# A change to a kernel

A Trainium2 kernel in Tile for eight cores. Each change is traced through the code before it is run; then its result is given, and at the end why.

## The reference

~~~python
import numpy as np
import jax
import jax.numpy as jnp
def _softmax(x, axis=-1):
    return jax.nn.softmax(x, axis=axis)
def _gelu(x):
    return jax.nn.gelu(x, approximate=True)
def _silu(x):
    return jax.nn.silu(x)
def _sigmoid(x):
    return jax.nn.sigmoid(x)
def _layernorm(x, axis=-1, eps=1e-05):
    m = jnp.mean(x, axis=axis, keepdims=True)
    v = jnp.var(x, axis=axis, keepdims=True)
    return (x - m) / jnp.sqrt(v + eps)
def _scatter_add(tgt, idx, src, axis=0):
    return tgt.at[idx].add(src)
def _segment_sum(src, seg, n):
    return jax.ops.segment_sum(src, seg, n)
kernel_name = 'mk_adj_ffn_d1_adj_r2_be54ae'
def setup_float32(seed: int=0):
    np.random.seed(seed)
    _w = jnp.asarray
    def _rec_inputs():
        import jax
        import jax.numpy as jnp
        _gk = jax.random.key(0)
        x = -0.000125 + 0.9999 * jax.random.normal(jax.random.fold_in(_gk, 1), (16, 512, 256), jnp.float32)
        _a = jax.random.bernoulli(jax.random.fold_in(_gk, 2), 0.015625, (512, 512))
        _a = jnp.logical_or(_a, jnp.swapaxes(_a, -1, -2))
        _a = jnp.logical_or(_a, jnp.eye(512, dtype=bool))
        _af = _a.astype(jnp.float32)
        adj = _af
        return (x, adj)
    x, adj = _rec_inputs()
    def _L0_gnn_setup():
        import jax, jax.numpy as jnp
        import numpy as np
        ALPHA = 0.2
        key = jax.random.key(0)
        k0, k1, k2, k3 = jax.random.split(key, 4)
        B, N, C, F = (64, 512, 256, 256)
        x = jax.random.normal(k0, (B, N, C), dtype=jnp.float32)
        W = jax.random.normal(k1, (C, F), dtype=jnp.float32) * (1.414 / np.sqrt(C + F))
        a = jax.random.normal(k2, (2 * F, 1), dtype=jnp.float32) * (1.414 / np.sqrt(2 * F + 1))
        beta = jnp.ones((1,), dtype=jnp.float32)
        mask = (jax.random.uniform(k3, (N, N)) < 0.3).astype(jnp.float32)
        return {'x': x, 'W': W, 'a': a, 'beta': beta, 'mask': mask}
    _L0_gnn_all = _L0_gnn_setup()
    _L0_gnn_in = {k: v for k, v in _L0_gnn_all.items() if k in ('W', 'a', 'beta')}
    del _L0_gnn_all
    def _L0_ffn_setup():
        import jax, jax.numpy as jnp
        import numpy as np
        B, S, D, DFF, E, K = (4, 1024, 256, 512, 8, 2)
        key = jax.random.key(0)
        ks = jax.random.split(key, 5)
        x = jax.random.normal(ks[0], (B, S, D), dtype=jnp.float32)
        Wg = jax.random.normal(ks[1], (D, E), dtype=jnp.float32) * 0.02
        bg = jnp.zeros((E,), dtype=jnp.float32)
        W1 = jax.random.normal(ks[2], (E, D, 2 * DFF), dtype=jnp.float32) * 0.02
        b1 = jnp.zeros((E, 2 * DFF), dtype=jnp.float32)
        W2 = jax.random.normal(ks[3], (E, DFF, D), dtype=jnp.float32) * 0.02
        b2 = jnp.zeros((E, D), dtype=jnp.float32)
        return {'x': x, 'Wg': Wg, 'bg': bg, 'W1': W1, 'b1': b1, 'W2': W2, 'b2': b2}
    _L0_ffn_all = _L0_ffn_setup()
    _L0_ffn_in = {k: v for k, v in _L0_ffn_all.items() if k in ('Wg', 'bg', 'W1', 'b1', 'W2', 'b2')}
    del _L0_ffn_all
    return {'x': x, 'adj': adj, 'L0_gnn_W': _L0_gnn_in['W'], 'L0_gnn_a': _L0_gnn_in['a'], 'L0_gnn_beta': _L0_gnn_in['beta'], 'L0_ffn_Wg': _L0_ffn_in['Wg'], 'L0_ffn_bg': _L0_ffn_in['bg'], 'L0_ffn_W1': _L0_ffn_in['W1'], 'L0_ffn_b1': _L0_ffn_in['b1'], 'L0_ffn_W2': _L0_ffn_in['W2'], 'L0_ffn_b2': _L0_ffn_in['b2']}
def reference_float32(x, adj, L0_gnn_W, L0_gnn_a, L0_gnn_beta, L0_ffn_Wg, L0_ffn_bg, L0_ffn_W1, L0_ffn_b1, L0_ffn_W2, L0_ffn_b2):
    import jax
    import jax.numpy as jnp
    def _L0_gnn_ref(x, W, a, beta, mask):
        import jax, jax.numpy as jnp
        import numpy as np
        ALPHA = 0.2
        F_ = W.shape[1]
        h = jnp.einsum('bnc,cf->bnf', x, W)
        a1, a2 = (a[:F_, 0], a[F_:, 0])
        s1 = jnp.einsum('bnf,f->bn', h, a1)
        s2 = jnp.einsum('bnf,f->bn', h, a2)
        e = jax.nn.leaky_relu(s1[:, :, None] + s2[:, None, :], negative_slope=ALPHA)
        e = e * mask[None, :, :]
        att = jax.nn.softmax(e, axis=2)
        h_prime = jnp.einsum('bij,bjf->bif', att, h)
        return jax.nn.elu(h_prime + beta * h)
    def _L0_ffn_ref(x, Wg, bg, W1, b1, W2, b2):
        import jax, jax.numpy as jnp
        import numpy as np
        B, S, D, DFF, E, K = (4, 1024, 256, 512, 8, 2)
        n_experts = W1.shape[0]
        logits = jnp.einsum('bsd,de->bse', x, Wg) + bg
        topk_vals, topk_idx = jax.lax.top_k(logits, K)
        topk_w = jax.nn.softmax(topk_vals, axis=-1)
        one_hot = jax.nn.one_hot(topk_idx, n_experts, dtype=x.dtype)
        weights_per_expert = jnp.einsum('bske,bsk->bse', one_hot, topk_w)
        h = jnp.einsum('bsd,edf->bsef', x, W1) + b1
        a, g = jnp.split(h, 2, axis=-1)
        act = jax.nn.silu(a) * g
        expert_out = jnp.einsum('bsef,efd->bsed', act, W2) + b2
        return jnp.einsum('bse,bsed->bsd', weights_per_expert, expert_out)
    x = x + _L0_gnn_ref(_layernorm(x, axis=-1), L0_gnn_W, L0_gnn_a, L0_gnn_beta, adj)
    x = x + _L0_ffn_ref(_layernorm(x, axis=-1), L0_ffn_Wg, L0_ffn_bg, L0_ffn_W1, L0_ffn_b1, L0_ffn_W2, L0_ffn_b2)
    return x
_drawn_inputs = setup_float32
def setup_float32(seed=0):
    import zlib
    import numpy as np
    out = dict(_drawn_inputs(seed))
    spreads = {'L0_ffn_bg': (0.0, 0.301), 'L0_ffn_b1': (0.0, 0.8), 'L0_ffn_b2': (0.0, 0.1)}
    factors = {'L0_ffn_W1': 3.885, 'L0_ffn_W2': 3.853}
    for name, (base, spread) in spreads.items():
        noise = np.random.default_rng([zlib.crc32(name.encode()), seed]).standard_normal(out[name].shape)
        drawn = base * np.exp(spread * noise) if base else spread * noise
        out[name] = jnp.asarray(drawn.astype(out[name].dtype))
    for name, factor in factors.items():
        out[name] = (out[name] * factor).astype(out[name].dtype)
    return out
def setup_inputs():
    return {k: jnp.asarray(v).astype(jnp.bfloat16) for k, v in setup_float32(0).items()}
def reference(**inputs):
    out = reference_float32(**{k: v.astype(jnp.float32) for k, v in inputs.items()})
    return jax.tree.map(lambda v: v.astype(jnp.bfloat16), out)
~~~

## The kernel

This version passes the check below.

~~~python
import concourse.bass as bass
import concourse.tile as tile
from concourse import mybir
from concourse.libnrt import PhysicalAddress, get_dma_mask_from_physical, logical_to_physical_core_id
from concourse.masks import make_identity
F32 = mybir.dt.float32
BF16 = mybir.dt.bfloat16
U32 = mybir.dt.uint32
I32 = mybir.dt.int32
ACT = mybir.ActivationFunctionType
ALU = mybir.AluOpType
ENG = mybir.EngineType
NB, T, P, D, E, DFF = 2, 4, 128, 256, 8, 512
N = T * P
NT = NB * T
def input_shard_spec():
    return {"x": (("core_a", "core_b", "hbm"), None, None)}
def chip_core(arm, rank):
    lg = arm.logical - arm.logical % 8 + rank
    return logical_to_physical_core_id(lg % 128, arm.node_id_4, trn_type="TRN2")
def kernel(tc: tile.TileContext, ins: dict, outs: list) -> None:
    nc = tc.nc
    out = outs[0]
    from contextlib import ExitStack
    with ExitStack() as st:
        const = st.enter_context(tc.sbuf_pool(name="const", bufs=1))
        work = st.enter_context(tc.sbuf_pool(name="work", bufs=2))
        small = st.enter_context(tc.sbuf_pool(name="small", bufs=4))
        ps = st.enter_context(tc.psum_pool(name="ps", bufs=4))
        ps2 = st.enter_context(tc.psum_pool(name="ps2", bufs=2))
        nc.scalar.preload_act_table_set("natural_log_exp_and_others")
        x_nat, adj = [], const.tile([P, T, N], BF16, name="adj")
        for b in range(NB):
            xt = const.tile([P, T, D], BF16, name=f"x{b}")
            nc.sync.dma_start(out=xt[:], in_=ins["x"][b].rearrange("(p t) c -> p t c", t=T))
            x_nat.append(xt)
            if b == 0:
                Wt = const.tile([P, 2, D], BF16, name="Wt")
                nc.scalar.dma_start(out=Wt[:], in_=ins["L0_gnn_W"].rearrange("(k p) f -> p k f", p=P))
                a_bc = const.tile([P, 2 * D], BF16, name="a_bc")
                nc.scalar.dma_start(out=a_bc[:], in_=ins["L0_gnn_a"].rearrange("f o -> (o f)").partition_broadcast(P))
                nc.sync.dma_start(out=adj[:], in_=ins["adj"].rearrange("(p t) j -> p t j", t=T))
        beta = const.tile([P, 1], BF16, name="beta")
        nc.scalar.dma_start(out=beta[:], in_=ins["L0_gnn_beta"][:].partition_broadcast(P))
        Wg = const.tile([P, 2, E], BF16, name="Wg")
        nc.scalar.dma_start(out=Wg[:], in_=ins["L0_ffn_Wg"].rearrange("(k p) e -> p k e", p=P))
        bg = const.tile([1, E], BF16, name="bg")
        nc.scalar.dma_start(out=bg[:], in_=ins["L0_ffn_bg"][:].unsqueeze(0))
        b1r = const.tile([E, 2 * DFF], BF16, name="b1r")
        nc.scalar.dma_start(out=b1r[:], in_=ins["L0_ffn_b1"][:, :])
        b2r = const.tile([E, D], BF16, name="b2r")
        nc.scalar.dma_start(out=b2r[:], in_=ins["L0_ffn_b2"][:, :])
        W1 = const.tile([P, E, 2, 2 * DFF], BF16, name="W1")
        W2 = const.tile([P, E, 4, D], BF16, name="W2")
        for e in range(E):
            nc.sync.dma_start(out=W1[:, e], in_=ins["L0_ffn_W1"][e].rearrange("(k p) f -> p k f", p=P))
            nc.sync.dma_start(out=W2[:, e], in_=ins["L0_ffn_W2"][e].rearrange("(k p) f -> p k f", p=P))
        idf = const.tile([P, P], F32, name="idf")
        make_identity(nc, idf[:])
        idb = const.tile([P, P], BF16, name="idb")
        nc.vector.tensor_copy(idb[:], idf[:])
        onesf = const.tile([P, P], F32, name="onesf")
        nc.vector.memset(onesf[:], 1.0)
        meanb = const.tile([P, P], BF16, name="meanb")
        nc.vector.memset(meanb[:], 1.0 / D)
        eps = const.tile([P, 1], F32, name="eps")
        nc.vector.memset(eps[:], 1e-5)
        iota8 = const.tile([P, T, E], F32, name="iota8")
        nc.gpsimd.iota(iota8[:], pattern=[[0, T], [1, E]], base=0, channel_multiplier=0, allow_small_or_imprecise_dtypes=True)
        Wgf = const.tile([P, 2, E], F32, name="Wgf")
        nc.vector.tensor_copy(Wgf[:], Wg[:])
        bgf = const.tile([1, E], F32, name="bgf")
        nc.vector.tensor_copy(bgf[:], bg[:])
        betaf = const.tile([P, 1], F32, name="betaf")
        nc.vector.tensor_copy(betaf[:], beta[:])
        cm = ps.tile([P, D], F32, name="cm", tag="ps")
        for k in range(2):
            nc.tensor.matmul(cm[:], lhsT=meanb[:], rhs=Wt[:, k], start=k == 0, stop=k == 1)
        Wc = const.tile([P, 2, D + 2], F32, name="Wc")
        Whi = const.tile([P, 2, D + 2], BF16, name="Whi")
        Wlo = const.tile([P, 2, D + 2], BF16, name="Wlo")
        junk = const.tile([P, D], F32, name="junk")
        for k in range(2):
            nc.vector.tensor_tensor(Wc[:, k, 0:D], Wt[:, k], cm[:], op=ALU.subtract)
            for v in range(2):
                nc.vector.tensor_tensor_reduce(
                    out=junk[:], in0=Wc[:, k, 0:D], in1=a_bc[:, v * D : (v + 1) * D], scale=1.0, scalar=0.0,
                    op0=ALU.mult, op1=ALU.add, accum_out=Wc[:, k, D + v : D + v + 1],
                )
        nc.vector.tensor_copy(Whi[:], Wc[:])
        nc.vector.tensor_tensor(Wlo[:], Wc[:], Whi[:], op=ALU.subtract)
        x1m = const.tile([P, NT, D], F32, name="x1m")
        xnT = const.tile([P, 2, NT, P], BF16, name="xnT")
        w8 = const.tile([P, NT, E], F32, name="w8")
        def rstd_of(mv, tag):
            l = small.tile([P, T], F32, name="lnv", tag="lnv" + tag)
            nc.scalar.activation(l[:], mv[:, :, 1], ACT.Ln, bias=eps[:])
            r = small.tile([P, T], F32, name="rstd", tag="rstd" + tag)
            nc.scalar.activation(r[:], l[:], ACT.Exp, scale=-0.5)
            return r
        for b in range(NB):
            xb = x_nat[b]
            mv = small.tile([P, T, 2], F32, name="mv")
            for t in range(T):
                bs = small.tile([P, 6], F32, name="bs")
                nc.vector.bn_stats(out=bs[:], in_=xb[:, t])
                nc.vector.bn_aggr(out=mv[:, t], in_=bs[:])
            rstd = rstd_of(mv, "1")
            brs = small.tile([P, T], F32, name="brs")
            nc.vector.tensor_scalar(brs[:], rstd[:], betaf[:, 0:1], None, op0=ALU.mult)
            xT = work.tile([P, 2, T, P], BF16, name="xT")
            pT = ps.tile([P, 2, T, P], BF16, name="pT", tag="ps")
            for k in range(2):
                for t in range(T):
                    nc.tensor.transpose(pT[:, k, t], xb[:, t, k * P : (k + 1) * P], idb[:])
            nc.vector.tensor_copy(xT[:], pT[:])
            hb = work.tile([P, T, D + 1], BF16, name="hb")
            nc.vector.memset(hb[:, :, D : D + 1], 1.0)
            bh = work.tile([P, T, D], F32, name="bh")
            s12 = small.tile([P, T, 2], F32, name="s12")
            for t in range(T):
                ph = ps.tile([P, D + 2], F32, name="ph", tag="ps")
                i = 0
                for Wx in (Whi, Wlo):
                    for k in range(2):
                        nc.tensor.matmul(ph[:], lhsT=xT[:, k, t], rhs=Wx[:, k], start=i == 0, stop=i == 3)
                        i += 1
                nc.vector.tensor_scalar(s12[:, t], ph[:, D : D + 2], rstd[:, t : t + 1], None, op0=ALU.mult)
                nc.scalar.activation(hb[:, t, 0:D], ph[:, 0:D], ACT.Copy, scale=rstd[:, t : t + 1])
                nc.scalar.activation(bh[:, t], ph[:, 0:D], ACT.Copy, scale=brs[:, t : t + 1])
            s2b = ps2.tile([P, T, P], F32, name="s2b", tag="s2b")
            for t in range(T):
                dg = work.tile([P, P], F32, name="dg")
                nc.vector.tensor_scalar(dg[:], idf[:], s12[:, t, 1:2], None, op0=ALU.mult)
                nc.tensor.matmul(s2b[:, t], lhsT=onesf[:], rhs=dg[:], start=True, stop=True)
            s2s = work.tile([P, T, P], F32, name="s2s")
            nc.scalar.activation(s2s[:], s2b[:], ACT.Copy)
            v = work.tile([P, T, D], F32, name="v")
            for t in range(T):
                u = work.tile([P, T, P], F32, name="u")
                nc.gpsimd.tensor_scalar(u[:], s2s[:], 1.0, s12[:, t, 0:1], op0=ALU.mult, op1=ALU.add)
                z = work.tile([P, T, P], F32, name="z")
                zx = small.tile([P, 1], F32, name="zx")
                nc.vector.tensor_tensor_reduce(
                    out=z[:], in0=u[:], in1=adj[:, t].rearrange("p (q c) -> p c q", c=T), scale=1.0, scalar=-3.0e38,
                    op0=ALU.mult, op1=ALU.max, accum_out=zx[:],
                )
                nz = small.tile([P, 1], F32, name="nz")
                nc.vector.tensor_scalar(nz[:], zx[:], -1.0, None, op0=ALU.mult)
                ng = small.tile([P, 1], F32, name="ng")
                nc.vector.scalar_tensor_tensor(ng[:], in0=nz[:], scalar=0.2, in1=nz[:], op0=ALU.mult, op1=ALU.min)
                E1 = work.tile([P, T, P], BF16, name="E1")
                nc.scalar.activation(E1[:], z[:], ACT.Exp, bias=ng[:])
                E2 = work.tile([P, T, P], BF16, name="E2")
                nc.scalar.activation(E2[:], z[:], ACT.Exp, bias=ng[:], scale=0.2)
                Eb = work.tile([P, T, P], BF16, name="Eb")
                nc.vector.tensor_tensor(Eb[:], E1[:], E2[:], op=ALU.max)
                pE = ps.tile([P, T, P], BF16, name="pE", tag="ps")
                for c in range(T):
                    nc.tensor.transpose(pE[:, c], Eb[:, c], idb[:])
                ET = work.tile([P, T, P], BF16, name="ET")
                nc.vector.tensor_copy(ET[:], pE[:])
                pH = ps2.tile([P, D + 1], F32, name="pH", tag="pH")
                for c in range(T):
                    nc.tensor.matmul(pH[:], lhsT=ET[:, c], rhs=hb[:, c], start=c == 0, stop=c == T - 1)
                ri = small.tile([P, 1], F32, name="ri")
                nc.vector.reciprocal(ri[:], pH[:, D : D + 1])
                nc.vector.scalar_tensor_tensor(v[:, t], in0=pH[:, 0:D], scalar=ri[:], in1=bh[:, t], op0=ALU.mult, op1=ALU.add)
            ex = work.tile([P, T, D], F32, name="ex")
            nc.scalar.activation(ex[:], v[:], ACT.Exp)
            r = work.tile([P, T, D], F32, name="r")
            nc.vector.scalar_tensor_tensor(r[:], in0=v[:], scalar=0.0, in1=xb[:], op0=ALU.max, op1=ALU.add)
            xs = x1m[:, b * T : (b + 1) * T]
            nc.vector.scalar_tensor_tensor(xs, in0=ex[:], scalar=1.0, in1=r[:], op0=ALU.min, op1=ALU.add)
            mv2 = small.tile([P, T, 2], F32, name="mv2")
            for t in range(T):
                bs = small.tile([P, 6], F32, name="bs2")
                nc.vector.bn_stats(out=bs[:], in_=x1m[:, b * T + t])
                nc.vector.bn_aggr(out=mv2[:, t], in_=bs[:])
            rstd2 = rstd_of(mv2, "2")
            plg = ps2.tile([P, T, E], F32, name="plg", tag="s2b")
            for t in range(T):
                xn = work.tile([P, D], F32, name="xn")
                nc.vector.tensor_scalar(
                    xn[:], x1m[:, b * T + t], mv2[:, t, 0:1], rstd2[:, t : t + 1], op0=ALU.subtract, op1=ALU.mult
                )
                pX = ps.tile([P, 2, P], F32, name="pX", tag="ps")
                for k in range(2):
                    nc.tensor.transpose(pX[:, k], xn[:, k * P : (k + 1) * P], idf[:])
                xf = work.tile([P, 2, P], F32, name="xf")
                nc.vector.tensor_copy(xf[:], pX[:])
                nc.scalar.activation(xnT[:, :, b * T + t], pX[:], ACT.Copy)
                for k in range(2):
                    nc.tensor.matmul(plg[:, t], lhsT=xf[:, k], rhs=Wgf[:, k], start=k == 0, stop=False)
                nc.tensor.matmul(plg[:, t], lhsT=onesf[0:1, :], rhs=bgf[:], start=False, stop=True)
            lg = small.tile([P, T, E], F32, name="lg")
            nc.vector.tensor_copy(lg[:], plg[:])
            m8 = small.tile([P, T, E], F32, name="m8")
            i8 = small.tile([P, T, E], U32, name="i8")
            for t in range(T):
                nc.vector.max(out=m8[:, t], in_=lg[:, t])
                nc.vector.max_index(out=i8[:, t], in_max=m8[:, t], in_values=lg[:, t])
            wv = small.tile([P, T, 2], F32, name="wv")
            dm = small.tile([P, T], F32, name="dm")
            nc.vector.tensor_tensor(dm[:], m8[:, :, 1], m8[:, :, 0], op=ALU.subtract)
            ed = small.tile([P, T], F32, name="ed")
            nc.scalar.activation(ed[:], dm[:], ACT.Exp)
            e1 = small.tile([P, T], F32, name="e1")
            nc.vector.tensor_scalar(e1[:], ed[:], 1.0, None, op0=ALU.add)
            nc.vector.reciprocal(wv[:, :, 0], e1[:])
            nc.vector.tensor_tensor(wv[:, :, 1], wv[:, :, 0], ed[:], op=ALU.mult)
            fi = small.tile([P, T, 2], F32, name="fi")
            nc.vector.tensor_copy(fi[:], i8[:, :, 0:2])
            oh = small.tile([P, 2, T, E], F32, name="oh")
            for q in range(2):
                nc.vector.tensor_tensor(oh[:, q], iota8[:], fi[:, :, q : q + 1].to_broadcast([P, T, E]), op=ALU.is_equal)
                nc.vector.tensor_tensor(oh[:, q], oh[:, q], wv[:, :, q : q + 1].to_broadcast([P, T, E]), op=ALU.mult)
            nc.vector.tensor_tensor(w8[:, b * T : (b + 1) * T], oh[:, 0], oh[:, 1], op=ALU.add)
        idb8 = idb[0:E, 0:E]
        b1T = const.tile([P, 2 * T, E], F32, name="b1T")
        pB = ps2.tile([P, 2 * T, E], BF16, name="pB", tag="s2b")
        for m in range(2 * T):
            nc.tensor.transpose(pB[:, m], b1r[:, m * P : (m + 1) * P], idb8)
        nc.vector.tensor_copy(b1T[:], pB[:])
        for t in range(NT):
            pW = ps.tile([E, P], F32, name="pW", tag="ps")
            nc.tensor.transpose(pW[:], w8[:, t], idf[:])
            wT = work.tile([E, P], BF16, name="wT")
            nc.vector.tensor_copy(wT[:], pW[:])
            pb2 = ps2.tile([P, D], F32, name="pb2", tag="pH")
            nc.tensor.matmul(pb2[:], lhsT=wT[:], rhs=b2r[:], start=True, stop=True)
            nc.vector.scalar_tensor_tensor(x1m[:, t], in0=x1m[:, t], scalar=-1.0, in1=pb2[:], op0=ALU.add, op1=ALU.add)
        for e in range(E):
            for b in range(NB):
                act = work.tile([P, T, N], BF16, name="act")
                for m in range(T):
                    pa = ps.tile([P, N], F32, name="pa", tag="ps")
                    pg = ps.tile([P, N], F32, name="pg", tag="ps")
                    for k in range(2):
                        rhs = xnT[:, k, b * T : (b + 1) * T].rearrange("p t q -> p (t q)")
                        nc.tensor.matmul(pa[:], lhsT=W1[:, e, k, m * P : (m + 1) * P], rhs=rhs, start=k == 0, stop=k == 1)
                    for k in range(2):
                        rhs = xnT[:, k, b * T : (b + 1) * T].rearrange("p t q -> p (t q)")
                        nc.tensor.matmul(pg[:], lhsT=W1[:, e, k, DFF + m * P : DFF + (m + 1) * P], rhs=rhs, start=k == 0, stop=k == 1)
                    sa = work.tile([P, N], BF16, name="sa")
                    nc.scalar.activation(sa[:], pa[:], ACT.Silu, bias=b1T[:, m, e : e + 1])
                    nc.vector.scalar_tensor_tensor(act[:, m], in0=pg[:], scalar=b1T[:, T + m, e : e + 1], in1=sa[:], op0=ALU.add, op1=ALU.mult)
                for t in range(T):
                    py = ps2.tile([P, D], F32, name="py", tag="pH")
                    for m in range(T):
                        nc.tensor.matmul(py[:], lhsT=act[:, m, t * P : (t + 1) * P], rhs=W2[:, e, m], start=m == 0, stop=m == T - 1)
                    nc.vector.scalar_tensor_tensor(
                        x1m[:, b * T + t], in0=py[:], scalar=w8[:, b * T + t, e : e + 1], in1=x1m[:, b * T + t],
                        op0=ALU.mult, op1=ALU.add,
                    )
        ob = const.tile([P, NT, D], BF16, name="ob")
        nc.vector.tensor_copy(ob[:], x1m[:])
        every = const.tile([P, 8, NT * D], BF16, name="every")
        with tc.collective(replica_groups=[list(range(8))], shared_outs=[every[:]], sems=1) as cc:
            (sem,) = cc.sems
            for arm in tc.SwitchCoreId([ENG.Pool, ENG.SP]):
                rank = arm.logical % 8
                root = PhysicalAddress.from_phys(chip_core(arm, 0))
                if rank == 0:
                    total = 0
                    for r in range(1, 8):
                        total += bin(get_dma_mask_from_physical(chip_core(arm, r), chip_core(arm, 0))).count("1")
                    for b in range(NB):
                        nc.sync.dma_start(
                            out=out[b].rearrange("(p t) c -> p t c", t=T), in_=ob[:, b * T : (b + 1) * T]
                        )
                    cc.wait_entry_barrier(synchronizes=[every[:]])
                    cc.wait_inc(sem, total, acquire=[every[:]])
                    for r in range(1, 8):
                        for b in range(NB):
                            nc.sync.dma_start(
                                out=out[r * NB + b].rearrange("(p t) c -> p (t c)", t=T),
                                in_=every[:, r, b * T * D : (b + 1) * T * D],
                            )
                else:
                    cc.remote_dma(
                        out_ap=every[:, rank], in_ap=ob[:].rearrange("p t c -> p (t c)"), remote_sem=sem,
                        local_sem=None, pid=root.pnc, routing_id=arm.pa.rid,
                        dma_engine_mask=get_dma_mask_from_physical(arm.pa.phys, chip_core(arm, 0)),
                    )
~~~

## The check

Each version is built for the chip and then run in the instruction-level simulator with its race detector on. The run must end, and the outputs must be finite and agree with the reference within bounds. A version can fail by a data race, a semaphore race, a deadlock, NaN or inf, wrong values, a read of memory that it has not written, or a refusal by the build. The simulator fills memory that was never written with NaN and refuses most reads of bytes that still belong to an earlier tile. Tile gives a tile its slot at its first write; tiles of one tag take their slots in the order in which the code first writes them, while other ready work may be reordered; a deadlock over slots is found when the kernel is built.

## Change 1, to the kernel above

~~~diff
--- before.py
+++ after.py
@@ -2,6 +2,7 @@
 import concourse.tile as tile
 from concourse import mybir
 from concourse.libnrt import PhysicalAddress, get_dma_mask_from_physical, logical_to_physical_core_id
+from concourse.ap import dram_disjoint_views
 from concourse.masks import make_identity
 F32 = mybir.dt.float32
 BF16 = mybir.dt.bfloat16
@@ -13,6 +14,10 @@
 NB, T, P, D, E, DFF = 2, 4, 128, 256, 8, 512
 N = T * P
 NT = NB * T
+CAP = NB * N
+NBLK = (2 * CAP + E * (P - 1)) // P
+PW = D + 8
+BIG = 1.0e6
 def input_shard_spec():
     return {"x": (("core_a", "core_b", "hbm"), None, None)}
 def chip_core(arm, rank):
@@ -67,6 +72,47 @@
         nc.vector.memset(eps[:], 1e-5)
         iota8 = const.tile([P, T, E], F32, name="iota8")
         nc.gpsimd.iota(iota8[:], pattern=[[0, T], [1, E]], base=0, channel_multiplier=0, allow_small_or_imprecise_dtypes=True)
+        base8 = const.tile([P, T, E], F32, name="base8")
+        nc.gpsimd.iota(base8[:], pattern=[[0, T], [CAP, E]], base=0, channel_multiplier=0, allow_small_or_imprecise_dtypes=True)
+        iotap = const.tile([P, 1], F32, name="iotap")
+        nc.gpsimd.iota(iotap[:], pattern=[[0, 1]], base=0, channel_multiplier=1, allow_small_or_imprecise_dtypes=True)
+        iotab = const.tile([P, NBLK, E], F32, name="iotab")
+        nc.gpsimd.iota(iotab[:], pattern=[[1, NBLK], [0, E]], base=0, channel_multiplier=0, allow_small_or_imprecise_dtypes=True)
+        iotae = const.tile([P, NBLK, E], F32, name="iotae")
+        nc.gpsimd.iota(iotae[:], pattern=[[0, NBLK], [1, E]], base=0, channel_multiplier=0, allow_small_or_imprecise_dtypes=True)
+        step8 = const.tile([P, E, E], F32, name="step8")
+        nc.gpsimd.iota(step8[:], pattern=[[0, E], [P, E]], base=0, channel_multiplier=0, allow_small_or_imprecise_dtypes=True)
+        tri8 = const.tile([P, E, E], F32, name="tri8")
+        nc.vector.memset(tri8[:], 1.0)
+        nc.gpsimd.affine_select(tri8[:], tri8[:], pattern=[[1, E], [-1, E]], compare_op=ALU.is_ge, fill=0.0, base=0, channel_multiplier=0)
+        tokp = const.tile([P, 2, NB, T], F32, name="tokp")
+        nc.gpsimd.iota(tokp[:], pattern=[[CAP, 2], [N, NB], [1, T]], base=0, channel_multiplier=T, allow_small_or_imprecise_dtypes=True)
+        upf = const.tile([P, P], F32, name="upf")
+        nc.vector.memset(upf[:], 1.0)
+        nc.gpsimd.affine_select(upf[:], upf[:], pattern=[[1, P]], compare_op=ALU.is_ge, fill=0.0, base=-1, channel_multiplier=-1)
+        upb = const.tile([P, P], BF16, name="upb")
+        nc.vector.tensor_copy(upb[:], upf[:])
+        onesb = const.tile([P, P], BF16, name="onesb")
+        nc.vector.memset(onesb[:], 1.0)
+        xsd = nc.dram_tensor("xs", [E * CAP, PW // 2], U32)
+        y2 = nc.dram_tensor("y2", [2 * CAP, D], BF16)
+        xs3 = xsd[:, :]
+        def unordered(ins_, group):
+            tc.declare_no_dep(ins_.ins, group=group, reason="rows differ")
+            tc.add_to_no_dep_group(group, ins_.ins)
+            scat[group].append(ins_.ins)
+        def after_all(ins_, group):
+            for w in scat[group]:
+                tc.add_manual_dep(
+                    ins_.ins, w.name, mybir.DependencyInfo(mybir.DependencyClass.Sync, mybir.DependencyReason.DATA), reason="scattered rows"
+                )
+        scat = {"xs": [], "y2": []}
+        zr = const.tile([P, PW // 2], U32, name="zr")
+        nc.vector.memset(zr[:], 0)
+        nc.sync.dma_start(
+            out=xsd.rearrange("(e r) c -> r e c", e=E)[0:P], in_=zr[:].unsqueeze(1).to_broadcast([P, E, PW // 2])
+        )
+        masks = const.tile([P, NT, E], BF16, name="masks")
         Wgf = const.tile([P, 2, E], F32, name="Wgf")
         nc.vector.tensor_copy(Wgf[:], Wg[:])
         bgf = const.tile([1, E], F32, name="bgf")
@@ -90,7 +136,6 @@
         nc.vector.tensor_copy(Whi[:], Wc[:])
         nc.vector.tensor_tensor(Wlo[:], Wc[:], Whi[:], op=ALU.subtract)
         x1m = const.tile([P, NT, D], F32, name="x1m")
-        xnT = const.tile([P, 2, NT, P], BF16, name="xnT")
         w8 = const.tile([P, NT, E], F32, name="w8")
         def rstd_of(mv, tag):
             l = small.tile([P, T], F32, name="lnv", tag="lnv" + tag)
@@ -116,7 +161,7 @@
             nc.vector.tensor_copy(xT[:], pT[:])
             hb = work.tile([P, T, D + 1], BF16, name="hb")
             nc.vector.memset(hb[:, :, D : D + 1], 1.0)
-            bh = work.tile([P, T, D], F32, name="bh")
+            bh = work.tile([P, T, D], F32, name="bh", bufs=1)
             s12 = small.tile([P, T, 2], F32, name="s12")
             for t in range(T):
                 ph = ps.tile([P, D + 2], F32, name="ph", tag="ps")
@@ -135,7 +180,7 @@
                 nc.tensor.matmul(s2b[:, t], lhsT=onesf[:], rhs=dg[:], start=True, stop=True)
             s2s = work.tile([P, T, P], F32, name="s2s")
             nc.scalar.activation(s2s[:], s2b[:], ACT.Copy)
-            v = work.tile([P, T, D], F32, name="v")
+            v = work.tile([P, T, D], F32, name="v", bufs=1)
             for t in range(T):
                 u = work.tile([P, T, P], F32, name="u")
                 nc.gpsimd.tensor_scalar(u[:], s2s[:], 1.0, s12[:, t, 0:1], op0=ALU.mult, op1=ALU.add)
@@ -166,9 +211,9 @@
                 ri = small.tile([P, 1], F32, name="ri")
                 nc.vector.reciprocal(ri[:], pH[:, D : D + 1])
                 nc.vector.scalar_tensor_tensor(v[:, t], in0=pH[:, 0:D], scalar=ri[:], in1=bh[:, t], op0=ALU.mult, op1=ALU.add)
-            ex = work.tile([P, T, D], F32, name="ex")
+            ex = work.tile([P, T, D], F32, name="ex", bufs=1)
             nc.scalar.activation(ex[:], v[:], ACT.Exp)
-            r = work.tile([P, T, D], F32, name="r")
+            r = work.tile([P, T, D], F32, name="r", bufs=1)
             nc.vector.scalar_tensor_tensor(r[:], in0=v[:], scalar=0.0, in1=xb[:], op0=ALU.max, op1=ALU.add)
             xs = x1m[:, b * T : (b + 1) * T]
             nc.vector.scalar_tensor_tensor(xs, in0=ex[:], scalar=1.0, in1=r[:], op0=ALU.min, op1=ALU.add)
@@ -178,18 +223,20 @@
                 nc.vector.bn_stats(out=bs[:], in_=x1m[:, b * T + t])
                 nc.vector.bn_aggr(out=mv2[:, t], in_=bs[:])
             rstd2 = rstd_of(mv2, "2")
+            pku = [work.tile([P, T, PW // 2], U32, name=f"pk{q}") for q in range(2)]
+            pk = [u_[:].bitcast(BF16) for u_ in pku]
             plg = ps2.tile([P, T, E], F32, name="plg", tag="s2b")
             for t in range(T):
                 xn = work.tile([P, D], F32, name="xn")
                 nc.vector.tensor_scalar(
                     xn[:], x1m[:, b * T + t], mv2[:, t, 0:1], rstd2[:, t : t + 1], op0=ALU.subtract, op1=ALU.mult
                 )
+                nc.scalar.activation(pk[0][:, t, 0:D], xn[:], ACT.Copy)
                 pX = ps.tile([P, 2, P], F32, name="pX", tag="ps")
                 for k in range(2):
                     nc.tensor.transpose(pX[:, k], xn[:, k * P : (k + 1) * P], idf[:])
                 xf = work.tile([P, 2, P], F32, name="xf")
                 nc.vector.tensor_copy(xf[:], pX[:])
-                nc.scalar.activation(xnT[:, :, b * T + t], pX[:], ACT.Copy)
                 for k in range(2):
                     nc.tensor.matmul(plg[:, t], lhsT=xf[:, k], rhs=Wgf[:, k], start=k == 0, stop=False)
                 nc.tensor.matmul(plg[:, t], lhsT=onesf[0:1, :], rhs=bgf[:], start=False, stop=True)
@@ -214,14 +261,93 @@
             oh = small.tile([P, 2, T, E], F32, name="oh")
             for q in range(2):
                 nc.vector.tensor_tensor(oh[:, q], iota8[:], fi[:, :, q : q + 1].to_broadcast([P, T, E]), op=ALU.is_equal)
+            mk = masks[:, b * T : (b + 1) * T]
+            nc.vector.tensor_tensor(mk, oh[:, 0], oh[:, 1], op=ALU.add)
+            pR = ps2.tile([P, T, E], F32, name="pR", tag="s2b")
+            for t in range(T):
+                nc.tensor.matmul(pR[:, t], lhsT=upb[:], rhs=masks[:, b * T + t], start=True, stop=b * T + t == 0)
+                for u_ in range(b * T + t):
+                    nc.tensor.matmul(pR[:, t], lhsT=onesb[:], rhs=masks[:, u_], start=False, stop=u_ == b * T + t - 1)
+            pos8 = small.tile([P, T, E], F32, name="pos8")
+            nc.vector.tensor_tensor(pos8[:], pR[:], base8[:], op=ALU.add)
+            ohp = small.tile([P, 2, T, E], F32, name="ohp")
+            for q in range(2):
+                nc.vector.tensor_tensor(ohp[:, q], oh[:, q], pos8[:], op=ALU.mult)
+            posf = small.tile([P, 2, T], F32, name="posf")
+            nc.vector.tensor_reduce(posf[:], ohp[:], axis=mybir.AxisListType.X, op=ALU.add)
+            posi = small.tile([P, 2, T], U32, name="posi")
+            nc.vector.tensor_copy(posi[:], posf[:])
+            nc.vector.tensor_copy(pk[1][:, :, 0:D], pk[0][:, :, 0:D])
+            for q in range(2):
+                meta = pku[q][:].bitcast(F32)[:, :, D // 2 : D // 2 + 2]
+                nc.vector.tensor_copy(meta[:, :, 0], tokp[:, q, b])
+                nc.vector.tensor_copy(meta[:, :, 1], wv[:, :, q])
+                nc.vector.memset(pk[q][:, :, D + 4 : PW], 0.0)
+            for t in range(T):
+                for q in range(2):
+                    sc = nc.gpsimd.indirect_dma_start(
+                        out=xsd[:, :], out_offset=bass.IndirectOffsetOnAxis(ap=posi[:, q, t : t + 1], axis=0),
+                        in_=pku[q][:, t], in_offset=None,
+                    )
+                    unordered(sc, "xs")
+            for q in range(2):
                 nc.vector.tensor_tensor(oh[:, q], oh[:, q], wv[:, :, q : q + 1].to_broadcast([P, T, E]), op=ALU.mult)
             nc.vector.tensor_tensor(w8[:, b * T : (b + 1) * T], oh[:, 0], oh[:, 1], op=ALU.add)
-        idb8 = idb[0:E, 0:E]
-        b1T = const.tile([P, 2 * T, E], F32, name="b1T")
-        pB = ps2.tile([P, 2 * T, E], BF16, name="pB", tag="s2b")
+        pC = ps2.tile([P, E], F32, name="pC", tag="pH")
+        for t in range(NT):
+            nc.tensor.matmul(pC[:], lhsT=onesb[:], rhs=masks[:, t], start=t == 0, stop=t == NT - 1)
+        cnt = const.tile([P, E], F32, name="cnt")
+        nc.vector.tensor_copy(cnt[:], pC[:])
+        X = mybir.AxisListType.X
+        t88 = const.tile([P, E, E], F32, name="t88")
+        nblk = const.tile([P, E], F32, name="nblk")
+        nc.vector.tensor_tensor(t88[:], cnt[:].unsqueeze(2).to_broadcast([P, E, E]), step8[:], op=ALU.is_gt)
+        nc.vector.tensor_reduce(nblk[:], t88[:], axis=X, op=ALU.add)
+        cum = const.tile([P, E], F32, name="cum")
+        nc.vector.tensor_tensor(t88[:], tri8[:], nblk[:].unsqueeze(1).to_broadcast([P, E, E]), op=ALU.mult)
+        nc.vector.tensor_reduce(cum[:], t88[:], axis=X, op=ALU.add)
+        le = const.tile([P, NBLK, E], F32, name="le")
+        lm = const.tile([P, NBLK, E], F32, name="lm")
+        nc.vector.tensor_tensor(le[:], cum[:].unsqueeze(1).to_broadcast([P, NBLK, E]), iotab[:], op=ALU.is_le)
+        eb = const.tile([P, NBLK], F32, name="eb")
+        nc.vector.tensor_reduce(eb[:], le[:], axis=X, op=ALU.add)
+        nc.vector.tensor_tensor(lm[:], le[:], nblk[:].unsqueeze(1).to_broadcast([P, NBLK, E]), op=ALU.mult)
+        cb = const.tile([P, NBLK], F32, name="cb")
+        nc.vector.tensor_reduce(cb[:], lm[:], axis=X, op=ALU.add)
+        nc.vector.tensor_tensor(cb[:], iotab[:, :, 0], cb[:], op=ALU.subtract)
+        oe = const.tile([P, NBLK, E], F32, name="oe")
+        nc.vector.tensor_tensor(oe[:], iotae[:], eb[:].unsqueeze(2).to_broadcast([P, NBLK, E]), op=ALU.is_equal)
+        nc.vector.tensor_tensor(lm[:], oe[:], cnt[:].unsqueeze(1).to_broadcast([P, NBLK, E]), op=ALU.mult)
+        nb_ = const.tile([P, NBLK], F32, name="nb_")
+        nc.vector.tensor_reduce(nb_[:], lm[:], axis=X, op=ALU.add)
+        c128 = const.tile([P, NBLK], F32, name="c128")
+        nc.vector.tensor_scalar(c128[:], cb[:], float(P), None, op0=ALU.mult)
+        st_ = const.tile([P, NBLK], F32, name="st_")
+        nc.vector.scalar_tensor_tensor(st_[:], in0=nb_[:], scalar=float(-P), in1=c128[:], op0=ALU.add, op1=ALU.min)
+        nc.vector.tensor_scalar(st_[:], st_[:], 0.0, None, op0=ALU.max)
+        slot = const.tile([P, NBLK], F32, name="slot")
+        nc.vector.tensor_scalar(slot[:], st_[:], iotap[:, 0:1], None, op0=ALU.add)
+        v1 = const.tile([P, NBLK], F32, name="v1")
+        nc.vector.tensor_tensor(v1[:], slot[:], c128[:], op=ALU.is_ge)
+        inval = const.tile([P, NBLK], F32, name="inval")
+        nc.vector.tensor_tensor(inval[:], slot[:], nb_[:], op=ALU.is_lt)
+        nc.vector.tensor_tensor(inval[:], inval[:], v1[:], op=ALU.mult)
+        nc.vector.tensor_scalar(inval[:], inval[:], -BIG, BIG, op0=ALU.mult, op1=ALU.add)
+        ecl = const.tile([P, NBLK], F32, name="ecl")
+        nc.vector.tensor_scalar(ecl[:], eb[:], float(E - 1), None, op0=ALU.min)
+        etab = const.tile([P, NBLK], I32, name="etab")
+        nc.vector.tensor_copy(etab[:], ecl[:])
+        rowf = const.tile([P, NBLK], F32, name="rowf")
+        nc.vector.scalar_tensor_tensor(rowf[:], in0=ecl[:], scalar=float(CAP), in1=st_[:], op0=ALU.mult, op1=ALU.add)
+        rtab = const.tile([P, NBLK], I32, name="rtab")
+        nc.vector.tensor_copy(rtab[:], rowf[:])
+        oeT = const.tile([E, NBLK], BF16, name="oeT")
+        nc.vector.tensor_scalar(oeT[:], ecl[0:E], iotap[0:E, 0:1], None, op0=ALU.is_equal)
+        pb1 = ps2.tile([P, 2 * T, NBLK], F32, name="pb1", tag="s2b")
         for m in range(2 * T):
-            nc.tensor.transpose(pB[:, m], b1r[:, m * P : (m + 1) * P], idb8)
-        nc.vector.tensor_copy(b1T[:], pB[:])
+            nc.tensor.matmul(pb1[:, m], lhsT=b1r[:, m * P : (m + 1) * P], rhs=oeT[:], start=True, stop=True)
+        b1s = const.tile([P, 2 * T, NBLK], F32, name="b1s")
+        nc.vector.tensor_copy(b1s[:], pb1[:])
         for t in range(NT):
             pW = ps.tile([E, P], F32, name="pW", tag="ps")
             nc.tensor.transpose(pW[:], w8[:, t], idf[:])
@@ -230,31 +356,55 @@
             pb2 = ps2.tile([P, D], F32, name="pb2", tag="pH")
             nc.tensor.matmul(pb2[:], lhsT=wT[:], rhs=b2r[:], start=True, stop=True)
             nc.vector.scalar_tensor_tensor(x1m[:, t], in0=x1m[:, t], scalar=-1.0, in1=pb2[:], op0=ALU.add, op1=ALU.add)
-        for e in range(E):
-            for b in range(NB):
-                act = work.tile([P, T, N], BF16, name="act")
+        for j in range(NBLK):
+            row = nc.sync.value_load(rtab[0:1, j : j + 1], min_val=0, max_val=E * CAP - P)
+            xgu = work.tile([P, PW // 2], U32, name="xg", bufs=4)
+            ld = nc.sync.dma_start(out=xgu[:], in_=xs3[bass.ds(row, P), :])
+            after_all(ld, "xs")
+            xg = xgu[:].bitcast(BF16)
+            xm = xgu[:].bitcast(F32)[:, D // 2 : D // 2 + 2]
+            di = small.tile([P, 1], U32, name="di")
+            nc.vector.tensor_scalar(di[:], xm[:, 0:1], inval[:, j : j + 1], 2 * BIG, op0=ALU.max, op1=ALU.min)
+            pG = ps.tile([P, 2, P], BF16, name="pG", tag="ps")
+            for k in range(2):
+                nc.tensor.transpose(pG[:, k], xg[:, k * P : (k + 1) * P], idb[:])
+            xgT = work.tile([P, 2, P], BF16, name="xgT")
+            nc.vector.tensor_copy(xgT[:], pG[:])
+            er = nc.tensor.value_load(etab[0:1, j : j + 1], min_val=0, max_val=E - 1)
+            pa = ps.tile([P, T, P], F32, name="pa", tag="ps")
+            pg = ps.tile([P, T, P], F32, name="pg", tag="ps")
+            sa = work.tile([P, T, P], BF16, name="sa")
+            act = work.tile([P, T, P], BF16, name="act")
+            for h, pp in ((0, pa), (1, pg)):
                 for m in range(T):
-                    pa = ps.tile([P, N], F32, name="pa", tag="ps")
-                    pg = ps.tile([P, N], F32, name="pg", tag="ps")
                     for k in range(2):
-                        rhs = xnT[:, k, b * T : (b + 1) * T].rearrange("p t q -> p (t q)")
-                        nc.tensor.matmul(pa[:], lhsT=W1[:, e, k, m * P : (m + 1) * P], rhs=rhs, start=k == 0, stop=k == 1)
-                    for k in range(2):
-                        rhs = xnT[:, k, b * T : (b + 1) * T].rearrange("p t q -> p (t q)")
-                        nc.tensor.matmul(pg[:], lhsT=W1[:, e, k, DFF + m * P : DFF + (m + 1) * P], rhs=rhs, start=k == 0, stop=k == 1)
-                    sa = work.tile([P, N], BF16, name="sa")
-                    nc.scalar.activation(sa[:], pa[:], ACT.Silu, bias=b1T[:, m, e : e + 1])
-                    nc.vector.scalar_tensor_tensor(act[:, m], in0=pg[:], scalar=b1T[:, T + m, e : e + 1], in1=sa[:], op0=ALU.add, op1=ALU.mult)
-                for t in range(T):
-                    py = ps2.tile([P, D], F32, name="py", tag="pH")
-                    for m in range(T):
-                        nc.tensor.matmul(py[:], lhsT=act[:, m, t * P : (t + 1) * P], rhs=W2[:, e, m], start=m == 0, stop=m == T - 1)
-                    nc.vector.scalar_tensor_tensor(
-                        x1m[:, b * T + t], in0=py[:], scalar=w8[:, b * T + t, e : e + 1], in1=x1m[:, b * T + t],
-                        op0=ALU.mult, op1=ALU.add,
-                    )
+                        c0 = h * DFF + m * P
+                        nc.tensor.matmul(
+                            pp[:, m], lhsT=W1[:, bass.ds(er, 1), k, c0 : c0 + P].squeeze(1), rhs=xgT[:, k], start=k == 0, stop=k == 1
+                        )
+            for m in range(T):
+                nc.scalar.activation(sa[:, m], pa[:, m], ACT.Silu, bias=b1s[:, m, j : j + 1])
+                nc.vector.scalar_tensor_tensor(act[:, m], in0=pg[:, m], scalar=b1s[:, T + m, j : j + 1], in1=sa[:, m], op0=ALU.add, op1=ALU.mult)
+            py = ps2.tile([P, D], F32, name="py", tag="pH")
+            for m in range(T):
+                nc.tensor.matmul(py[:], lhsT=act[:, m], rhs=W2[:, bass.ds(er, 1), m].squeeze(1), start=m == 0, stop=m == T - 1)
+            yb = work.tile([P, D], BF16, name="yb")
+            nc.scalar.activation(yb[:], py[:], ACT.Copy, scale=xm[:, 1:2])
+            sc = nc.gpsimd.indirect_dma_start(
+                out=y2[:, :], out_offset=bass.IndirectOffsetOnAxis(ap=di[:, 0:1], axis=0), in_=yb[:], in_offset=None,
+                bounds_check=2 * CAP - 1, oob_is_err=False,
+            )
+            unordered(sc, "y2")
         ob = const.tile([P, NT, D], BF16, name="ob")
-        nc.vector.tensor_copy(ob[:], x1m[:])
+        yl = const.tile([P, 2, NB, T, D], BF16, name="yl")
+        for b in range(NB):
+            for q in range(2):
+                r0 = q * CAP + b * N
+                ld = nc.sync.dma_start(out=yl[:, q, b], in_=y2[r0 : r0 + N, :].rearrange("(p t) c -> p t c", t=T))
+                after_all(ld, "y2")
+            ys = work.tile([P, T, D], F32, name="ys", bufs=1)
+            nc.vector.tensor_tensor(ys[:], yl[:, 0, b], yl[:, 1, b], op=ALU.add)
+            nc.vector.tensor_tensor(ob[:, b * T : (b + 1) * T], ys[:], x1m[:, b * T : (b + 1) * T], op=ALU.add)
         every = const.tile([P, 8, NT * D], BF16, name="every")
         with tc.collective(replica_groups=[list(range(8))], shared_outs=[every[:]], sems=1) as cc:
             (sem,) = cc.sems
~~~

### Trace

1. The hunks in diff order.
 - Constants: `CAP` = 2*512 = 1024, `NBLK` = (2048+1016)//128 = 23, `PW` = 264, `BIG` = 1e6. One import is never used.
 - New const tiles: iotas, `tri8`, `upf`, `upb`, `onesb`, `zr`, `masks`. New DRAM `xs` [8192,132] U32 and `y2` [2048,256] BF16. Helpers `unordered` and `after_all`.
 - `xnT` is removed. `bh`, `v`, `ex`, `r` go to `bufs=1`.
 - `pk0`/`pk1` pack the rows. `xn` goes to `pk[0]` instead of `pX` to `xnT`.
 - Routing: `pR` (tag s2b), `posi`, 16 scatters into `xs`.
 - Tables from `pC` (tag pH). `b1T`/`pB` become `b1s`/`pb1` (tag s2b).
 - The expert loop becomes 23 blocks with register offsets; results are scattered to `y2`.
 - `ob` is formed from `yl`, `ys` and `x1m`.

2. Ranks. `affine_select` on `upf` keeps where -1-p+i >= 0, so `upb[p,i]`=1 for p<i. The first matmul of `pR[:, t]` gives an exclusive count within the tile. `for u_ in range(b * T + t)` adds full counts of earlier tiles. At b=0,t=0 there is one matmul with start and stop. At t=1 the second has `stop=u_ == 0`. At b=1,t=3 (index 7) there are 1+7 matmuls, the last at u_=6. The column groups of one bank run one after another, and a later start clears only written bits, not data, as the Trainium skill's PSUM page states. Finished columns survive.

3. Positions. `pos8` = rank + 1024e. `ohp` uses `oh` while it is still 0/1, because the `wv` multiply comes later in the code. Each sum over E has one nonzero term below 8192, exact in F32. `masks` holds only 0/1, since the two chosen experts differ. No two scatters share a row.

4. Packed row. U32 words 0..127 hold 256 bf16 values, `meta` is words 128 and 129, and `D + 4 : PW` = 260:264 is words 130 and 131. All 132 words are written before `in_=pku[q][:, t]`. `pk[1]` is copied from `pk[0]` after the t loop filled it, and `wv` is written before `meta`. The token number is q*1024+512b+4p+t, matching the "(p t)" layout. Closed.

5. Block tables. `nblk` counts s in 0..7 with cnt > 128s, which is ceil(cnt/128). `tri8` keeps j<=i, so `cum` is inclusive. `eb` counts cum<=j, which is the expert of block j. Sample with cnt 300 for expert 0: blocks 0, 1, 2 have c128 0, 128, 256 and st = min(c128, 172) = 0, 128, 172. Block 2 covers slots 172..299, and `v1` keeps only 256..299. Each row is valid exactly once. With cnt=50, st=0 and slots 50..127 are invalid. Block 22, when unused, has eb=8, ecl=7, nb_=0 and st=0, so `inval` is BIG everywhere. The bound sum ceil(n/128) <= floor(3064/128) = 23 means no expert block is lost.

6. Are rows read from `xs` always written? The zero DMA covers rows 0..127 of each expert's 1024. If cnt>=128, st+127 <= cnt-1, so all rows were scattered. If cnt<128, the remainder is zero. The highest row start is 7*1024+896 = 8064, equal to `E * CAP - P`. Closed.

7. Order in DRAM. Does a `xs` load run before some scatter? `after_all(ld, "xs")` adds a Sync edge from each of the 16 scatters to every load. The group lifts edges only between its own members. The zero write is not a member, so the first scatter, overlapping it, keeps its edge. Later scatters sit behind that one's wait if Pool issues them in code order. The Trainium skill's DMA page says only a completion semaphore orders DMAs, and a wait passed by the Pool sequencer before issuing serves that. If a later scatter were moved ahead of the first, its own edge to the zero write would be needed; whether the tracker keeps that edge is not printed. The zero DMA is early with few prerequisites. A small doubt remains.

8. `y2`. Valid rows have di = token in 0..2047. Invalid rows have di = max(token,1e6) > 2047 and are dropped by `bounds_check=2 * CAP - 1, oob_is_err=False`. Every token and q appears exactly once, so all 2048 rows are written, each by one scatter. `after_all(ld, "y2")` follows all 23. How the race detector treats index-driven writes is not printed; by actual rows they are disjoint.

9. Expert matmuls. `er` comes from `etab`, clamped to 7. `W1[:, bass.ds(er, 1), k, c0 : c0 + P].squeeze(1)` is [128,128], and c0 at h=1,m=3 is 896, within 1024. `pa` [P,4,128] F32 is 2048 bytes, one bank. All eight groups are written before ACT reads `pa` and DVE reads `pg`, and Tile orders same-bank accesses of a tile. `pG` is a bf16 transpose of even unit-step runs. Each DVE instruction has at most one PSUM tensor, `pG` or `pg`. `b1s[:, m, j]` is a one-hot product with K=8, giving the exact bf16 bias; m in 4..7 is the gate half, read as `T + m`. DMA never names PSUM.

10. Slots. Tag ps in the loop: pG, pa, pg per block over 4 slots; pG frees after `xgT`, pa after the activations and pg after the writes of `act`. s2b order is s2b, plg, pR per b, then pb1, each evacuated without needing a later s2b tile. pH takes the attention's pH, then pC, pb2, py, each read at once. With `bufs=1`, `bh` of b=1 waits for the last `v` write of b=0, whose pE and pH tiles come earlier in tag order. No cycle. PSUM is 4+2+2 = 8 banks.

11. SBUF in bytes, 32-byte rounding.
 - Old const kept: adj 4096, x 4096, weights and biases 53,856 (W1 32768, W2 16384, Wt, a_bc, b1r, b2r, three small ones), identities, ones and small ones 1824, Wc group 5216, x1m 8192, w8 256, ob 4096, every 32768: 114,400.
 - New const: 3904 for the setup, 4512 for the tables with b1s, yl 8192: total 131,008.
 - Work: attention and xn/xf 50,240, pk 8448, wT 512, xg 2176, xgT 1024, sa and act 4096, yb 1024, ys 4096: 71,616.
 - Small: 6912.
 - Sum 209,536. The limit is 224-16, about 208 KiB, by the Trainium skill's SBUF page. It fits by about 3,300 bytes.

12. Final sum. `x1m` carries the residual, -1 and weighted b2; `yl` adds the two weighted expert outputs, rounded to bf16. That extra rounding is comparable to the output's own. Zero rows yield finite values scaled by weight 0, so no NaN arises.

13. Weighing. No certain fault was found. The riskiest access is the `xs` load at a register row, closed by `after_all(ld, "xs")` and the zeroing DMA. Remaining risk lies in the detector's view of grouped scatters, the narrow SBUF margin and the builder's acceptance of the register-offset operands. The forecast is a pass.

Verdict before the run: it passes the check (chance of passing: 70 in 100).

### Result

The version passed the check.

## Why change 1 passed

A near version produced NaN or inf:

~~~text
concourse.bass_interp.WorkerFailure: Worker process crashed during simulation: 1 (exit code 1), 2 (exit code 1), 3 (exit code 1), 4 (exit code 1), 5 (exit code 1), 6 (exit code 1), 7 (exit code 1), 8 (exit code 1)
Worker 1 raised AssertionError: dram_disjoint_views violated on 'xs': p1 write StridedArrayDescriptor(base=0, dims=[(528, 8192), (2, 264), (1, 2)]) overlaps p0 write (inst I-539)
(The other workers' errors are in this exception's `raised`, and on stderr.)
~~~

From that version to this one (the hunks that bear on the fault; 2 others are left out):

~~~diff
--- before.py
+++ after.py
@@ -95,9 +95,22 @@
         onesb = const.tile([P, P], BF16, name="onesb")
         nc.vector.memset(onesb[:], 1.0)
-        xs = nc.dram_tensor("xs", [E * CAP, PW], BF16)
+        xsd = nc.dram_tensor("xs", [E * CAP, PW // 2], U32)
         y2 = nc.dram_tensor("y2", [2 * CAP, D], BF16)
-        xs3 = xs[:, :].unsqueeze(0)
-        xs_v = dram_disjoint_views(xs[:, :], 2 * NT)
-        y2_v = dram_disjoint_views(y2[:, :], NBLK)
+        xs3 = xsd[:, :]
+        def unordered(ins_, group):
+            tc.declare_no_dep(ins_.ins, group=group, reason="rows differ")
+            tc.add_to_no_dep_group(group, ins_.ins)
+            scat[group].append(ins_.ins)
+        def after_all(ins_, group):
+            for w in scat[group]:
+                tc.add_manual_dep(
+                    ins_.ins, w.name, mybir.DependencyInfo(mybir.DependencyClass.Sync, mybir.DependencyReason.DATA), reason="scattered rows"
+                )
+        scat = {"xs": [], "y2": []}
+        zr = const.tile([P, PW // 2], U32, name="zr")
+        nc.vector.memset(zr[:], 0)
+        nc.sync.dma_start(
+            out=xsd.rearrange("(e r) c -> r e c", e=E)[0:P], in_=zr[:].unsqueeze(1).to_broadcast([P, E, PW // 2])
+        )
         masks = const.tile([P, NT, E], BF16, name="masks")
         Wgf = const.tile([P, 2, E], F32, name="Wgf")
@@ -272,8 +286,9 @@
             for t in range(T):
                 for q in range(2):
-                    nc.gpsimd.indirect_dma_start(
-                        out=xs_v[(b * T + t) * 2 + q], out_offset=bass.IndirectOffsetOnAxis(ap=posi[:, q, t : t + 1], axis=0),
-                        in_=pk[q][:, t], in_offset=None,
+                    sc = nc.gpsimd.indirect_dma_start(
+                        out=xsd[:, :], out_offset=bass.IndirectOffsetOnAxis(ap=posi[:, q, t : t + 1], axis=0),
+                        in_=pku[q][:, t], in_offset=None,
                     )
+                    unordered(sc, "xs")
             for q in range(2):
                 nc.vector.tensor_tensor(oh[:, q], oh[:, q], wv[:, :, q : q + 1].to_broadcast([P, T, E]), op=ALU.mult)
@@ -306,9 +321,17 @@
         nb_ = const.tile([P, NBLK], F32, name="nb_")
         nc.vector.tensor_reduce(nb_[:], lm[:], axis=X, op=ALU.add)
+        c128 = const.tile([P, NBLK], F32, name="c128")
+        nc.vector.tensor_scalar(c128[:], cb[:], float(P), None, op0=ALU.mult)
+        st_ = const.tile([P, NBLK], F32, name="st_")
+        nc.vector.scalar_tensor_tensor(st_[:], in0=nb_[:], scalar=float(-P), in1=c128[:], op0=ALU.add, op1=ALU.min)
+        nc.vector.tensor_scalar(st_[:], st_[:], 0.0, None, op0=ALU.max)
         slot = const.tile([P, NBLK], F32, name="slot")
-        nc.vector.tensor_scalar(slot[:], cb[:], float(P), iotap[:, 0:1], op0=ALU.mult, op1=ALU.add)
+        nc.vector.tensor_scalar(slot[:], st_[:], iotap[:, 0:1], None, op0=ALU.add)
+        v1 = const.tile([P, NBLK], F32, name="v1")
+        nc.vector.tensor_tensor(v1[:], slot[:], c128[:], op=ALU.is_ge)
         inval = const.tile([P, NBLK], F32, name="inval")
-        nc.vector.tensor_tensor(inval[:], slot[:], nb_[:], op=ALU.is_ge)
-        nc.vector.tensor_scalar(inval[:], inval[:], BIG, None, op0=ALU.mult)
+        nc.vector.tensor_tensor(inval[:], slot[:], nb_[:], op=ALU.is_lt)
+        nc.vector.tensor_tensor(inval[:], inval[:], v1[:], op=ALU.mult)
+        nc.vector.tensor_scalar(inval[:], inval[:], -BIG, BIG, op0=ALU.mult, op1=ALU.add)
         ecl = const.tile([P, NBLK], F32, name="ecl")
         nc.vector.tensor_scalar(ecl[:], eb[:], float(E - 1), None, op0=ALU.min)
@@ -316,6 +339,5 @@
         nc.vector.tensor_copy(etab[:], ecl[:])
         rowf = const.tile([P, NBLK], F32, name="rowf")
-        nc.vector.tensor_scalar(rowf[:], cb[:], float(E - 1), float(P), op0=ALU.min, op1=ALU.mult)
-        nc.vector.scalar_tensor_tensor(rowf[:], in0=ecl[:], scalar=float(CAP), in1=rowf[:], op0=ALU.mult, op1=ALU.add)
+        nc.vector.scalar_tensor_tensor(rowf[:], in0=ecl[:], scalar=float(CAP), in1=st_[:], op0=ALU.mult, op1=ALU.add)
         rtab = const.tile([P, NBLK], I32, name="rtab")
         nc.vector.tensor_copy(rtab[:], rowf[:])
@@ -337,7 +359,9 @@
         for j in range(NBLK):
             row = nc.sync.value_load(rtab[0:1, j : j + 1], min_val=0, max_val=E * CAP - P)
-            xg = work.tile([P, PW], BF16, name="xg", bufs=4)
-            nc.sync.dma_start(out=xg[:], in_=xs3[0][bass.ds(row, P), :])
-            xm = xg[:, D : D + 4].bitcast(F32)
+            xgu = work.tile([P, PW // 2], U32, name="xg", bufs=4)
+            ld = nc.sync.dma_start(out=xgu[:], in_=xs3[bass.ds(row, P), :])
+            after_all(ld, "xs")
+            xg = xgu[:].bitcast(BF16)
+            xm = xgu[:].bitcast(F32)[:, D // 2 : D // 2 + 2]
             di = small.tile([P, 1], U32, name="di")
             nc.vector.tensor_scalar(di[:], xm[:, 0:1], inval[:, j : j + 1], 2 * BIG, op0=ALU.max, op1=ALU.min)
@@ -367,8 +391,9 @@
             yb = work.tile([P, D], BF16, name="yb")
             nc.scalar.activation(yb[:], py[:], ACT.Copy, scale=xm[:, 1:2])
-            nc.gpsimd.indirect_dma_start(
-                out=y2_v[j], out_offset=bass.IndirectOffsetOnAxis(ap=di[:, 0:1], axis=0), in_=yb[:], in_offset=None,
+            sc = nc.gpsimd.indirect_dma_start(
+                out=y2[:, :], out_offset=bass.IndirectOffsetOnAxis(ap=di[:, 0:1], axis=0), in_=yb[:], in_offset=None,
                 bounds_check=2 * CAP - 1, oob_is_err=False,
             )
+            unordered(sc, "y2")
         ob = const.tile([P, NT, D], BF16, name="ob")
         yl = const.tile([P, 2, NB, T, D], BF16, name="yl")
@@ -376,5 +401,6 @@
             for q in range(2):
                 r0 = q * CAP + b * N
-                nc.sync.dma_start(out=yl[:, q, b], in_=y2[r0 : r0 + N, :].rearrange("(p t) c -> p t c", t=T))
+                ld = nc.sync.dma_start(out=yl[:, q, b], in_=y2[r0 : r0 + N, :].rearrange("(p t) c -> p t c", t=T))
+                after_all(ld, "y2")
             ys = work.tile([P, T, D], F32, name="ys", bufs=1)
             nc.vector.tensor_tensor(ys[:], yl[:, 0, b], yl[:, 1, b], op=ALU.add)
~~~

The easiest place to break is the indirect scatter into a shared DRAM tensor. Its rows come from `posi`, so the code gives no fixed rows per scatter. The near version passed `out=xs_v[(b * T + t) * 2 + q]`, claiming disjoint views. Its message records a p1 write over `(528, 8192), (2, 264), (1, 2)`: all 8192 rows of 528 bytes, overlapping p0's write. By the message, then, a view's write must not overlap another view's recorded write. The whole-tensor record cannot meet that, although the actual rows differ.

This version writes `out=xsd[:, :]`, declares only the scatters of one group independent of one another with `unordered(sc, "xs")`, and gives every reader the 16 scatters as Sync dependencies through `after_all(ld, "xs")`. `y2` gets the same pair, with 23 scatters.

A second risk is unwritten rows. The near version has no zero fill, and its block start in `rowf` ignores the count, so a partial block would load rows no scatter wrote; NaN there is likely but the message does not show it. Although the result is labelled NaN or inf, the text printed is the overlap assertion. Here `st_` keeps a block within written rows when the count is at least 128, and the `zr` DMA covers each expert's first 128 rows otherwise.

The trace in hindsight. Steps 6 and 7 held: the block start with the `zr` rows closes unwritten reads, and `after_all` orders loads behind the scatters. The SBUF sum in step 11 recounts to 131,008 + 71,616 + 6,912 = 209,536, leaving about 3,300 of about 212,800. Step 7 left unclosed whether later scatters keep an edge to the zero write, and step 8 how the detector views index-driven writes; both lean on unprinted behaviour. The pass settles that the build accepts the register-offset operands and the space, and that the check reports no race over the grouped scatters. It does not show which edges the builder kept, and settles nothing about the chip.

To carry over. When indirect scatters share a DRAM tensor, check that the declared independence suits a write recorded as the whole tensor, that every later load still depends on all scatters, and that each row a block loads was written or zeroed.
